# A change to a kernel

A Trainium2 kernel in raw Bass. Each change is traced through the code before it is run; then its result is given, and at the end why.

## The inputs

The reference program's inputs, by name, type and shape:

~~~text
x: float32 [4, 512, 128]
ctx_1024: float32 [4, 77, 128]
mask_SxS_bc0: bool [512, 512]
mask_BxS2_if0: int32 [4, 77]
L0_xattn_Wq: float32 [128, 128]
L0_xattn_Wk: float32 [128, 128]
L0_xattn_Wv: float32 [128, 128]
L0_xattn_hist_W: float32 [128, 256]
L0_xattn_hist_b: float32 [256]
L0_xattn_hist_ln_g: float32 [256]
L0_xattn_hist_ln_b: float32 [256]
L0_xattn_ctx_W1: float32 [256, 64]
L0_xattn_ctx_b1: float32 [64]
L0_xattn_ctx_W2: float32 [64, 1]
L0_xattn_ctx_b2: float32 [1]
L0_xattn_kg_W1: float32 [256, 128]
L0_xattn_kg_b1: float32 [128]
L0_xattn_kg_ln_g: float32 [128]
L0_xattn_kg_ln_b: float32 [128]
L0_xattn_kg_W2: float32 [128, 144]
L0_xattn_kg_b2: float32 [144]
L0_xattn_proj_W: float32 [128, 128]
L0_xattn_proj_b: float32 [128]
L0_ffn_Wfc_s: float32 [128, 512]
L0_ffn_bfc_s: float32 [512]
L0_ffn_Wproj_s: float32 [512, 128]
L0_ffn_bproj_s: float32 [128]
L0_ffn_Wr: float32 [128, 8]
L0_ffn_Wfc: float32 [8, 128, 512]
L0_ffn_bfc: float32 [8, 512]
L0_ffn_Wproj: float32 [8, 512, 128]
L0_ffn_bproj: float32 [8, 128]
L1_xattn_Wk: float32 [128, 128]
L1_xattn_bk: float32 [128]
L1_xattn_Wv: float32 [128, 128]
L1_xattn_bv: float32 [128]
L1_xattn_Wq: float32 [128, 128]
L1_xattn_bq: float32 [128]
L1_xattn_Woff: float32 [80, 128]
L1_xattn_boff: float32 [80]
L1_xattn_Wo: float32 [128, 128]
L1_xattn_bo: float32 [128]
L1_ffn_gate_w: float32 [8, 128]
L1_ffn_expert_bias: float32 [8]
L1_ffn_w1: float32 [8, 128, 352]
L1_ffn_w2: float32 [8, 352, 128]
L1_ffn_w3: float32 [8, 128, 352]
L2_xattn_wq: float32 [128, 128]
L2_xattn_wk: float32 [128, 128]
L2_xattn_wv: float32 [128, 128]
L2_xattn_wo: float32 [128, 128]
L2_ffn_W1: float32 [8, 128, 512]
L2_ffn_b1: float32 [8, 512]
L2_ffn_W2: float32 [8, 512, 128]
L2_ffn_b2: float32 [8, 128]
L2_ffn_Wr: float32 [128, 8]
L2_ffn_br: float32 [8]
L3_xattn_W_qkv: float32 [128, 384]
L3_xattn_W_proj: float32 [128, 128]
L3_xattn_b_proj: float32 [128]
L3_ffn_w_q: float32 [128, 1024]
L3_ffn_keys: float32 [8, 32, 2, 64]
L3_ffn_w_down: float32 [8192, 128]
L3_ffn_w_up: float32 [8192, 128]
~~~

## The kernel

This version passes the check below. Parts that the changes do not touch are left out, as marked.

~~~python
from contextlib import ExitStack
import numpy as np
import concourse.bass as bass
from concourse import mybir
ALU = mybir.AluOpType
ACT = mybir.ActivationFunctionType
F32 = mybir.dt.float32
F32R = mybir.dt.float32r
BF16 = mybir.dt.bfloat16
U32 = mybir.dt.uint32
I32 = mybir.dt.int32
U8 = mybir.dt.uint8
AX_X = mybir.AxisListType.X
P = 128
B, T, D = 4, 512, 128
NT = T // P
S2 = 77
H, HD = 16, 8
EPS = 1e-5
SCALE = HD ** -0.5
NK = 5
E = 8
HID = 512
HID1 = 352
CH1 = [(0, 128), (128, 128), (256, 96)]
R = 103
# ... lines 27 to 39 stand in the diff
        self.eng, self.sem, self.n = eng, sem, 0
    def link(self, ins):
        self.n += 1
        ins.then_inc(self.sem, 1)
        self.eng.wait_ge(self.sem, self.n)
def build(nc, A, out, stop_after=99):
    with ExitStack() as ctx:
        used = [0]
        def sb(name, shape, dt=F32):
            used[0] += int(np.prod(shape[1:])) * (1 if dt == U8 else 4)
            return ctx.enter_context(nc.sbuf_tensor(name, shape, dt))
        def sem(name):
            return ctx.enter_context(nc.semaphore(name))
        ps = ctx.enter_context(nc.psum_tensor("ps", [P, 8, 512], F32))
# ... lines 54 to 82 left out
        ws1 = sb("ws1", [P, HID]); ws2 = sb("ws2", [P, 4, D]); bs0 = sb("bs0", [P, D])
        b1_0 = sb("b1_0", [P, E + 1, 4]); b1_2 = sb("b1_2", [P, E, 4])
        wide1 = sb("wide1", [P, E, HID]); wide2 = sb("wide2", [P, E, 4, D]); b2_rows = sb("b2_rows", [P, E, D])
        gated1 = sb("gated1", [P, E, HID1]); gated3 = sb("gated3", [P, E, HID1]); gated2 = sb("gated2", [P, E, 3, D])
# ... lines 87 to 89 left out
        keep = sb("keep", [RI, RT, T], U8)
# ... lines 91 to 96 left out
        lenb = sb("lenb", [P, 2])
        x_all = sb("x_all", [P, B, NT, D])
        stats16 = sb("stats16", [P, NTT, 6]); mv16 = sb("mv16", [P, NTT, 2]); rstd16 = sb("rstd16", [P, NTT])
        glog = sb("glog", [P, NTT, E]); gsel = sb("gsel", [P, NTT, E])
        gtop = sb("gtop", [P, NTT, 8]); gidx = sb("gidx", [P, NTT, 8], U32); gidf = sb("gidf", [P, NTT, 2])
        hot = sb("hot", [P, 2, NTT, E]); picked = sb("picked", [P, 2, NTT, E])
        hot_bf = sb("hot_bf", [P, NTT + 1, E], BF16); place = sb("place", [P, NTT, E])
        slot_f = sb("slot_f", [P, 2, NTT]); slot_i = sb("slot_i", [P, 2, NTT], I32)
        gval = sb("gval", [P, 2, NTT]); gs = sb("gs", [P, NTT]); gr = sb("gr", [P, NTT])
        before_bf = sb("before_bf", [P, P], BF16); ones_bf = sb("ones_bf", [P, P], BF16)
        region = sb("region", [P, E]); step_k = sb("step_k", [P, E]); upto = sb("upto", [P, E, E])
        iota_n = sb("iota_n", [P, NBLK])
# ... lines 109 to 115 stand in the diff
            n = int(np.prod(shape))
            v = arena[0:rows, at[0]:at[0] + n]
            at[0] += n
            assert at[0] <= ARENA, at[0]
            if dt is not F32:
                v = v.bitcast(dt)
            names = "abcd"[:len(shape)]
            if len(shape) > 1:
                v = v.rearrange(f"p ({' '.join(names)}) -> p {' '.join(names)}",
                                **{n_: s for n_, s in zip(names, shape)})
            return v
        done = sem("done")
        ln_stats = sem("ln_stats"); ln_mean = sem("ln_mean"); ln_rstd = sem("ln_rstd")
        ln_xn = sem("ln_xn"); ln_turned = sem("ln_turned"); ln_xnT = sem("ln_xnT")
        x_new = sem("x_new")
        dve_chain = sem("dve_chain"); act_chain = sem("act_chain"); pool_chain = sem("pool_chain")
        x_in = sem("x_in"); x_out = sem("x_out"); batch_in = sem("batch_in")
        loop_sems = [ln_stats, ln_mean, ln_rstd, ln_xn, ln_turned, ln_xnT, x_new, dve_chain,
                     act_chain, pool_chain, x_in, x_out, batch_in]
        def lsem(name):
            s = sem(name)
            loop_sems.append(s)
            return s
# ... lines 139 to 146 stand in the diff
        histw = carve(2 * D)
        histb = carve(2 * D, rows=S2); histg = carve(2 * D, rows=S2); histlb = carve(2 * D, rows=S2)
        cw1 = carve(2, 64); cb1 = carve(64, rows=S2); cw2 = carve(64, rows=S2); cb2 = carve(1, rows=S2)
        kw1 = carve(2, D); kb1 = carve(D, rows=B); kg = carve(D, rows=B); kb = carve(D, rows=B)
        kw2 = carve(H * 9); kb2 = carve(H * 9, rows=B)
        eh = carve(B, 2 * D, rows=S2); ehT = carve(B, 2, S2)
        hst = carve(B, 6, rows=S2); hmv = carve(B, 2, rows=S2); hrs = carve(B, rows=S2)
        aw1 = carve(B, 64, rows=S2); aws = carve(B, rows=S2); awt = carve(S2, rows=B); awn = carve(S2, rows=B)
        sm = carve(4, rows=B); awc = carve(B, rows=S2); ccT = carve(2, B)
        kh = carve(D, rows=B); khT = carve(B); kst = carve(6, rows=B); kmv = carve(2, rows=B)
        krs = carve(1, rows=B); kp = carve(H, 9, rows=B); kmx = carve(H, rows=B)
        wqt = carve(8, D); keyd = carve(8, 2 * PKN)
# ... lines 159 to 167 left out
        assert at[0] + NT * T // 4 + 6 <= ARENA, at[0]
        xs_d = nc.dram_tensor("xs_d", (SLOTS, D), F32, kind="Internal").ap()
        ys_d = nc.dram_tensor("ys_d", (SLOTS, D), F32, kind="Internal").ap()
        def load_wide(sp, group, up, down, bias):
            wcount[group] += 16 * (E + 2)
            sp.dma_start(wide1[:, :, :], A[up].rearrange("e d h -> d e h")).then_inc(W[group], 16)
            for e in range(E):
                sp.dma_start(wide2[:, e, :, :], A[down][e].rearrange("(c p) d -> p c d", p=P)).then_inc(W[group], 16)
            sp.dma_start(b2_rows[:, :, :], A[bias].rearrange("(a e) d -> a e d", a=1).to_broadcast([P, E, D])).then_inc(W[group], 16)
        p_const = sem("p_const"); p_pe = sem("p_pe"); p_dve = sem("p_dve"); p_act = sem("p_act")
        p_dvec = sem("p_dvec"); p_pool = sem("p_pool"); p_poolc = sem("p_poolc")
        p_far = sem("p_far"); p_kk = sem("p_kk"); p_flag = sem("p_flag"); p_end = sem("p_end")
        with nc.Block() as block:
            @block.sync
            def _(sp):
                def ld(group, dst, src):
                    wcount[group] += 16
                    sp.dma_start(dst, src).then_inc(W[group], 16)
                row = lambda v, n: v.rearrange("(a n) -> a n", a=1).to_broadcast([n, v.shape[0]])
                ld("kgen", ctx_sb, A["ctx_1024"].rearrange("b s d -> s b d"))
                ld("kgen", histw, A["hist_W"])
                ld("kgen", histb, row(A["hist_b"], S2))
                ld("kgen", histg, row(A["hist_ln_g"], S2))
                ld("kgen", histlb, row(A["hist_ln_b"], S2))
                ld("kgen", cw1, A["ctx_W1"].rearrange("(c p) n -> p c n", p=P))
                ld("kgen", cb1, row(A["ctx_b1"], S2))
                ld("kgen", cw2, row(A["ctx_W2"], S2))
                ld("kgen", cb2, row(A["ctx_b2"], S2))
                ld("kgen", kw1, A["kg_W1"].rearrange("(c p) n -> p c n", p=P))
                ld("kgen", kb1, row(A["kg_b1"], B))
                ld("kgen", kg, row(A["kg_ln_g"], B))
                ld("kgen", kb, row(A["kg_ln_b"], B))
                ld("kgen", kw2, A["kg_W2"])
                ld("kgen", kb2, row(A["kg_b2"], B))
                ld("p3", wqt, A["w_qT"].rearrange("(c p) d -> p c d", p=P))
                ld("attn0", wq0, A["Wq0"]); ld("attn0", wk0, A["Wk0"])
                ld("attn0", wv0, A["Wv0"]); ld("attn0", wp0[:, :], A["Wp0"])
                ld("attn0", pb0[:, :], row(A["bp0"], P))
                sp.wait_ge(p_const, 1)
                for t in range(RT):
                    lo, hi = max(0, R * t - 1), min(T, R * t + R + 1)
                    o = lo - (R * t - 1)
                    ld("keep", keep[o:o + hi - lo, t, :], A["mask"][lo:hi, :])
                ld("keep", mask_in, A["mask"].rearrange("(t p) n -> p t n", p=P))
                for t in range(RT):
                    n = min(R, T - R * t)
                    ld("keep", maskq[0:n, t, :], A["mask"][R * t:R * t + n, :])
                ld("misc", m77, A["mask2"].rearrange("(a b) s -> a b s", a=1).to_broadcast([P, B, S2]))
                for i, d in enumerate(wa):
                    for n in "qkvo":
                        ld("misc", d[n][:, :], A[f"w{n}{i + 1}"])
                ld("misc", woff[:, :], A["Woff"]); ld("misc", boff1[:, :], row(A["boff"], P))
                ld("misc", bq1[:, :], A["bq1"].rearrange("(n a) -> n a", a=1))
                ld("misc", bk1[:, :], A["bk1"].rearrange("(n a) -> n a", a=1))
                ld("misc", bv1[:, :], row(A["bv1"], P)); ld("misc", bo1[:, :], row(A["bo1"], P))
                ld("misc", bo3[:, :], row(A["bo3"], P))
                for i, n in enumerate(("Wr0", "Wr1", "Wr2")):
                    ld("misc", gw[:, i, :], A[n])
                ld("misc", gb[:, 0, :], row(A["eb1"], P)); ld("misc", gb[:, 1, :], row(A["br2"], P))
                ld("ffn0", ws1[:, :], A["Wfc_s"])
                ld("ffn0", ws2[:, :, :], A["Wproj_s"].rearrange("(c p) d -> p c d", p=P))
                ld("ffn0", b1_0[:, :, :], A["bfc"])
# ... lines 230 to 248 stand in the diff
                                                    pattern=pattern, channel_multiplier=mult))
                ch.link(nc.gpsimd.tensor_copy(ident_bf[:, :], ident[:, :]))
                ch.link(nc.gpsimd.memset(quadmask[:, :], 1.0))
                select(quadmask[:, :], ALU.is_ge, 0.0, 0, [[-32, 4]], 1)
                select(quadmask[:, :], ALU.is_ge, 0.0, 31, [[32, 4]], -1)
                ch.link(nc.gpsimd.memset(sel24, 0.0))
                select(sel24, ALU.not_equal, 1.0, -24, [[-32, 4]], 1)
                ch.link(nc.gpsimd.memset(first_row[:, :], 0.0))
                select(first_row[:, :], ALU.not_equal, NEG, 0, [[0, 1]], 1)
                ch.link(nc.gpsimd.memset(far_q[:, :], 0.0))
                select(far_q[:, :], ALU.is_ge, NEG, 0, [[-1, P + 2]], 1)
# ... lines 260 to 265 left out
            def _(pool):
                ch = Chain(pool, p_poolc)
                ch.link(nc.gpsimd.memset(zrow[:, :], 0.0))
# ... lines 269 to 274 left out
                ch.link(nc.gpsimd.memset(keep[:, :, :], 1))
                nc.gpsimd.memset(neghalf[:, :], -0.5).then_inc(p_const, 1)
                ch.link(nc.gpsimd.memset(keyd, 0.0))
                for c in range(8):
                    p_, hp = c // 4, c % 4
                    for u in range(2):
                        pool.dma_start(keyd[64 * u:64 * u + 64, c, PKN * u:PKN * u + PKN],
                                       A["keysT"][2 * hp + u, p_]).then_inc(W["last"], 16)
# ... lines 283 to 296 left out
                fl = dict(allow_small_or_imprecise_dtypes=True)
# ... lines 298 to 308 left out
                ch.link(nc.gpsimd.iota(region[:, :], [[CAP, E]], base=0, channel_multiplier=0, **fl))
                ch.link(nc.gpsimd.iota(step_k[:, :], [[BLK, E]], base=0, channel_multiplier=0, **fl))
                ch.link(nc.gpsimd.iota(iota_n[:, :], [[1, NBLK]], base=0, channel_multiplier=0, **fl))
# ... lines 312 to 321 left out
            def _(pe):
                pe.wait_ge(p_const, 2)
                pe.wait_ge(W["kgen"], wcount["kgen"])
# ... lines 325 to 368 left out
                pe.wait_ge(W["p3"], wcount["p3"])
                pe.wait_ge(W["last"], 16 * 16)
# ... lines 371 to 382 left out
            def _(dve):
# ... lines 384 to 401 left out
                for b in range(B):
                    src = ps[:, 3 + b // 2, (b % 2) * 256:(b % 2) * 256 + 256]
                    last = nc.vector.tensor_copy(ehT[:, b, :, :], src.rearrange("p (c s) -> p c s", c=2)[:, :, 0:S2])
                last.then_inc(p_dve, 1)
                dve.wait_ge(p_pe, 4)
                nc.vector.tensor_tensor(aw1, ps[0:S2, 5, 0:B * 64].rearrange("p (b n) -> p b n", b=B),
                                        cb1.unsqueeze(1).to_broadcast([S2, B, 64]), ALU.add).then_inc(p_dve, 1)
                dve.wait_ge(p_act, 2)
                ch.link(nc.vector.tensor_tensor(aw1, aw1, cw2.unsqueeze(1).to_broadcast([S2, B, 64]), ALU.mult))
# ... lines 411 to 431 left out
                nc.vector.tensor_tensor(kp, kp, kmx.unsqueeze(2).to_broadcast([B, H, 9]), ALU.subtract)\
# ... lines 433 to 436 left out
                nc.vector.tensor_tensor(kp, kp, kmx.unsqueeze(2).to_broadcast([B, H, 9]), ALU.mult)\
# ... lines 438 to 443 left out
                dve.wait_ge(W["misc"], wcount["misc"])
# ... lines 445 to 450 left out
                for gg in range(4):
                    for dx in range(3):
                        dst = kk[:, gg * 3 + dx, :].rearrange("b (r q) -> b r q", r=4)[:, :, 0:24]
                        last = nc.vector.tensor_copy(dst.rearrange("b r (y d) -> b r y d", y=3),
                                                     kp4[:, gg, :, :, dx].unsqueeze(3).to_broadcast([B, 4, 3, HD]))
                last.then_inc(p_kk, 1)
                dve.wait_ge(p_pe, 13)
                nc.vector.tensor_copy(wcol[:, :, :], ps[:, 6, 0:12 * B].rearrange("p (n b) -> p n b", n=12))
                dve.wait_ge(W["attn0"], wcount["attn0"])
# ... lines 460 to 467 left out
                dve.wait_ge(W["keep"], wcount["keep"])
# ... lines 469 to 473 left out
                dve.wait_ge(W["keep"], wcount["keep"])
                nc.vector.tensor_scalar(keep[:, :, :], keep[:, :, :], -1.0, 1.0, ALU.mult, ALU.add)
# ... lines 476 to 511 left out
        osb = carve(NT, H, HD + 1); den = carve(NT, H); num = carve(NT, D); tmp = carve(NT, D)
# ... lines 513 to 518 left out
        at[0] = branch
        HG = 4
        NG = H // HG
        ofq = carve(NT, H * NK)
        hat = carve(3, HG, NK, S2)
        hsc = carve(HG, NK, S2)
        hw = carve(HG, NK, S2)
        psc = carve(H, NK); pmx = carve(H)
        aTs = carve(2, HG, P, rows=S2)
        at[0] = branch + NT * H * NK
        offs = carve(NT, H * NK); off_i = carve(NT, H * NK, dt=I32); off_t = carve(NT, H * NK)
        at[0] = 0
# ... lines 531 to 537 stand in the diff
        hs = carve(4, T)
        at[0] = 3 * NTT * D
        yg = carve(4, 2, D)
        at[0] = 0
        sims = carve(16, PKN); eqk = carve(16, PKN); kmax = carve(16); kidx = carve(16)
        eid = carve(8); eidi = carve(8, dt=I32); esc = carve(8); dots = carve(8); hv = carve(8)
        rows_g = carve(PKH, 2 * D); junk = carve(D)
        rows_in = sem("rows_in"); scattered = sem("scattered"); gathered = [sem(f"gathered{i}") for i in range(4)]
        b_ready = lsem("b_ready")
        q0_mm = lsem("q0_mm"); q0_sb = lsem("q0_sb")
        m = {n: lsem("m_" + n) for n in ("stats", "mean", "rstd", "xn", "turn", "xnT", "log", "max", "exp", "hot", "place",
                                         "slot", "diff", "ediff", "scaled", "bmap", "T", "xT", "w", "up", "act",
                                         "gated", "down", "y", "sup", "sact", "sdown", "sadd", "added", "x0", "x1", "x2",
# ... lines 551 to 557 left out
        i1 = {n: lsem("i1_" + n) for n in ("nmm", "nsb", "ne", "q", "qsb", "k", "ksb", "kc", "kmr", "km", "amm", "amax",
                                           "mz", "mt", "q3m", "bmm", "exp", "pv", "osb", "e", "ee", "num", "turn")}
# ... lines 560 to 562 left out
        with nc.Fori(0, B) as b:
# ... lines 564 to 581 left out
            with nc.If(causal >= 1):
                with nc.Block() as block:
# ... lines 584 to 588 left out
                    def _(sp):
                        sp.wait_ge(i1["turn"], 1)
# ... lines 591 to 600 left out
                    def _(pe):
# ... lines 602 to 642 left out
                        def scores(gg, r):
# ... lines 644 to 650 left out
                            for t, o in ((0, 0), (1, 512), (3, 896), (2, 1024)):
# ... lines 652 to 654 left out
                                w_ = min(n_, P + 2)
                                mm = nc.tensor.matmul(at_(o, w_), ident_bf[:, :], far_k[:, 0:w_], start=False, stop=True)
# ... lines 657 to 694 left out
                        pe.wait_ge(i1["num"], 1)
                        for t in range(NT):
                            mm = nc.tensor.transpose(ps[:, 0, t * P:t * P + P], num[:, t, :], ident[:, :])
# ... lines 698 to 736 left out
                    def _(dve):
# ... lines 738 to 753 left out
                        def near_scores(t):
# ... lines 755 to 757 left out
                            for q_, k_, c in PAIRS:
                                ins = nc.vector.tensor_tensor(prod[:, n:n + c, :], ks[:, k_:k_ + c, :],
                                                              ps[:, s + q_, 0:P].unsqueeze(1).to_broadcast([P, c, D]), ALU.mult)
# ... lines 761 to 765 left out
                            ch.link(nc.vector.tensor_tensor(p2, nearw, near_dots.unsqueeze(1).to_broadcast([P, 2, 9, H]), ALU.mult))
# ... lines 767 to 819 left out
                        nc.vector.tensor_tensor(e01, e01, mA.unsqueeze(2).to_broadcast([P, NT, 2, H]), ALU.subtract)\
# ... lines 821 to 827 left out
                        wide = lambda v: v.unsqueeze(3).to_broadcast([P, NT, H, HD])
                        ch.link(nc.vector.tensor_tensor(four(tmp), v9[:, :, :, 0:HD], wide(e01[:, :, 0, :]), ALU.mult))
                        ch.link(nc.vector.tensor_tensor(four(num), osb[:, :, :, 0:HD], four(tmp), ALU.add))
                        ch.link(nc.vector.tensor_tensor(four(tmp), four(vm), wide(e01[:, :, 1, :]), ALU.mult))
                        ch.link(nc.vector.tensor_tensor(num, num, tmp, ALU.add))
                        nc.vector.tensor_tensor(four(num), four(num), wide(den), ALU.mult).then_inc(i1["num"], 1)
                clear_sems(loop_sems)
            with nc.Else():
# ... lines 836 to 859 left out
                with nc.Fori(0, H) as h:
                    with nc.Block() as block:
                        @block.vector
                        def _(dve):
# ... lines 864 to 888 left out
                            for t in range(RT):
# ... lines 890 to 892 left out
                                nc.vector.tensor_tensor(sc[0:RI, t % 2, 1:T + 1], ps[0:RI, t % 2, :], keep[:, t, :], ALU.mult)\
# ... lines 894 to 942 left out
                        def _(act):
                            for t in range(RT):
                                act.wait_ge(i0["m"], t + 1)
                                nc.scalar.activation(pr[0:R, t % 2, :], pr[0:R, t % 2, :], ACT.Exp, bias=mx[0:R, t:t + 1],
# ... lines 947 to 960 left out
            with nc.Block() as block:
# ... lines 962 to 967 left out
                def _(dve):
# ... lines 969 to 971 left out
                    nc.vector.tensor_tensor(x_all[:, bass.ds(b, 1), :, :].rearrange("p a t d -> p (a t) d"), x[:, :, :],
                                            pb0[:, :].unsqueeze(1).to_broadcast([P, NT, D]), ALU.add)
            clear_sems(loop_sems)
        xa = x_all[:, :, :, :].rearrange("p b t d -> p (b t) d")
        def moe(n):
            gated = n == 1
            chunks = CH1 if gated else [(c * P, P) for c in range(4)]
            NC = len(chunks)
            act_fn = (ACT.Gelu_apprx_tanh, ACT.Silu, ACT.Relu)[n]
            xt = lambda t: xnT_all[:, t // NT, t % NT * P:t % NT * P + P]
            with nc.Block() as block:
                @block.sync
                def _(sp):
                    def load(i):
                        r = sp.value_load(bmap[0:1, 1, i:i + 1], min_val=0, max_val=SLOTS - BLK)
                        if i >= 3:
                            sp.wait_ge(m["T"], i - 2)
                        sp.dma_start(xb[:, i % 3, :, :], xs_d[bass.ds(r, BLK), :].rearrange("(p c) d -> p c d", c=2))\
                            .then_inc(m[f"x{i % 3}"], 16)
                    def store(i):
                        r = sp.value_load(bmap[0:1, 1, i:i + 1], min_val=0, max_val=SLOTS - BLK)
                        sp.wait_ge(m["y"], i + 1)
                        sp.dma_start(ys_d[bass.ds(r, BLK), :].rearrange("(p c) d -> p c d", c=2), yb[:, i % 2, :, :])\
                            .then_inc(m[f"ys{i % 2}"], 16)
                    sp.wait_ge(m["bmap"], 1)
                    if n == 0:
                        sp.wait_ge(W["zero"], wcount["zero"])
                    sp.wait_ge(scattered, 16 * 2 * NTT * (n + 1))
                    for i in range(3):
                        load(i)
                    for i in range(NBLK):
                        if i + 3 < NBLK:
                            load(i + 3)
                        store(i)
                    if n == 0:
                        load_wide(sp, "ffn2", "W1", "W2", "b2")
                @block.gpsimd
                def _(pool):
# ... lines 1010 to 1017 left out
                    if n == 0:
                        pool.wait_ge(W["zero"], wcount["zero"])
                    for t in range(NTT):
                        for j in range(2):
# ... lines 1022 to 1024 left out
                            pool.indirect_dma_start(out=xs_d, in_=src[:, t, :], in_offset=None,
                                                    out_offset=bass.IndirectOffsetOnAxis(ap=slot_i[:, j, t:t + 1], axis=0))\
                                .then_inc(scattered, 16)
                    for i in range(2):
                        pool.wait_ge(m[f"ys{i}"], 16 * len(range(i, NBLK, 2)))
                    for t in range(NTT):
                        if t >= 4:
                            pool.wait_ge(m["added"], t - 3)
                        for j in range(2):
                            pool.indirect_dma_start(out=yg[:, t % 4, j, :], out_offset=None, in_=ys_d,
# ... lines 1035 to 1037 left out
                def _(dve):
# ... lines 1039 to 1050 left out
                    def route():
                        wide = lambda v: v.unsqueeze(2).to_broadcast([P, NTT, E])
                        bias = lambda i: gb[:, i:i + 1, :].to_broadcast([P, NTT, E])
# ... lines 1054 to 1056 left out
                        if n == 2:
                            ch.link(nc.vector.tensor_tensor(glog[:, :, :], lg, bias(1), ALU.add))
                        else:
                            ch.link(nc.vector.tensor_copy(glog[:, :, :], lg))
                        if gated:
# ... lines 1062 to 1069 left out
                            ch.link(nc.vector.tensor_tensor(gsel[:, :, :], glog[:, :, :], bias(0), ALU.add))
# ... lines 1071 to 1079 left out
                        for j in range(2):
                            nc.vector.tensor_tensor(hot[:, j, :, :], iota_e[:, :].unsqueeze(1).to_broadcast([P, NTT, E]),
# ... lines 1082 to 1086 left out
                    def slots():
                        dve.wait_ge(m["place"], 1)
                        pl = ps[:, 6, 0:NTT * E].rearrange("p (t e) -> p t e", t=NTT)
                        ch.link(nc.vector.tensor_tensor(place[:, :, :], pl, region[:, :].unsqueeze(1).to_broadcast([P, NTT, E]),
# ... lines 1091 to 1096 left out
                    def weigh():
                        if gated:
# ... lines 1099 to 1103 left out
                            for q in range(B):
                                qs = slice(NT * q, NT * q + NT)
                                g = lambda j: gval[:, j, qs].unsqueeze(2).to_broadcast([P, NT, D])
# ... lines 1107 to 1111 left out
                    def block_map():
                        cnt = ps[:, 6, NTT * E:NTT * E + E]
                        ch.link(nc.vector.tensor_tensor(over[:, :, :], cnt.unsqueeze(2).to_broadcast([P, E, E]),
                                                        step_k[:, :].unsqueeze(1).to_broadcast([P, E, E]), ALU.is_gt))
                        ch.link(nc.vector.tensor_reduce(nblk[:, :], over[:, :, :], AX_X, ALU.add))
                        ch.link(nc.vector.tensor_tensor(over[:, :, :], upto[:, :, :],
                                                        nblk[:, :].unsqueeze(1).to_broadcast([P, E, E]), ALU.mult))
                        ch.link(nc.vector.tensor_reduce(cum[:, :], over[:, :, :], AX_X, ALU.add))
                        ch.link(nc.vector.tensor_tensor(past[:, :, 0:E - 1], cum[:, 0:E - 1].unsqueeze(1).to_broadcast([P, NBLK, E - 1]),
                                                        iota_n[:, :].unsqueeze(2).to_broadcast([P, NBLK, E - 1]), ALU.is_le))
                        ch.link(nc.vector.tensor_tensor(pastn[:, :, 0:E - 1], past[:, :, 0:E - 1],
                                                        nblk[:, 0:E - 1].unsqueeze(1).to_broadcast([P, NBLK, E - 1]), ALU.mult))
# ... lines 1124 to 1126 left out
                        ch.link(nc.vector.tensor_scalar(ahead[:, :], ahead[:, :], float(BLK), None, ALU.mult))
                        ch.link(nc.vector.tensor_scalar(bmap_f[:, 1, :], bmap_f[:, 0, :], float(CAP), None, ALU.mult))
                        ch.link(nc.vector.tensor_tensor(bmap_f[:, 1, :], bmap_f[:, 1, :], ahead[:, :], ALU.add))
                        nc.vector.tensor_copy(bmap[:, :, :], bmap_f[:, :, :]).then_inc(m["bmap"], 1)
                        dve.wait_ge(m["bmap"], 1)
                    def gate_values():
                        dve.wait_ge(m["ediff"], 1)
                        ch.link(nc.vector.tensor_scalar(gr[:, :], gs[:, :], 1.0, None, ALU.add))
                        ch.link(nc.vector.reciprocal(gval[:, 0, :], gr[:, :]))
                        ch.link(nc.vector.tensor_tensor(gval[:, 1, :], gval[:, 0, :], gs[:, :], ALU.mult))
                    def shared():
                        for q in range(B):
                            dve.wait_ge(m["sdown"], q + 1)
                            y = ps[:, 5 if q % 2 else 0, :].rearrange("p (t d) -> p t d", t=NT)
                            ch.link(nc.vector.tensor_tensor(x_all[:, q, :, :], x_all[:, q, :, :], y, ALU.add))
                            nc.vector.tensor_tensor(x_all[:, q, :, :], x_all[:, q, :, :],
# ... lines 1143 to 1162 stand in the diff
                        for c, (lo, w) in enumerate(chunks):
                            u = NC * i + c
                            dve.wait_ge(m["act"], u + 1)
                            nc.vector.tensor_tensor(hT[0:w, i % 2, c, :], hT[0:w, i % 2, c, :], ps[0:w, 1 + u % 4, BLK:2 * BLK],
                                                    ALU.mult).then_inc(m["gated"], 1)
                    def result(i, one):
                        dve.wait_ge(m["down"], i + 1)
                        if i >= 2:
                            dve.wait_ge(m[f"ys{i % 2}"], 16 * (i // 2))
                        y = ps[:, 5 + i % 2, 0:BLK].rearrange("p (c d) -> p c d", c=2)
                        if gated:
                            nc.vector.tensor_copy(yb[:, i % 2, :, :], y).then_inc(m["y"], 1)
                        else:
                            nc.vector.tensor_tensor(yb[:, i % 2, :, :], y, b2_rows[:, one, :].to_broadcast([P, 2, D]), ALU.add)\
# ... lines 1177 to 1188 left out
                                ins.then_inc(m["added"], 1)
                    norms()
                    route()
                    if gated:
                        weigh()
                    slots()
                    if not gated:
                        weigh()
                    block_map()
                    if n == 0:
                        shared()
# ... lines 1200 to 1214 stand in the diff
                def _(pe):
                    def shared(q):
                        def up(q):
                            for c in range(4):
                                if q:
                                    pe.wait_ge(m["sact"], 4 * (q - 1) + c + 1)
                                nc.tensor.matmul(bnk(1 + c), ws1[:, c * P:c * P + P], xnT_all[:, q, :], start=True, stop=True)\
                                    .then_inc(m["sup"], 1)
                        if q == 0:
                            up(0)
                        if q + 1 < B:
# ... lines 1226 to 1229 left out
                        for t in range(NT):
                            for c in range(4):
                                mm = nc.tensor.matmul(ps[:, 5 if q % 2 else 0, t * P:t * P + P], hs[:, c, t * P:t * P + P],
                                                      ws2[:, c, :], start=c == 0, stop=c == 3)
# ... lines 1234 to 1242 left out
                    def turn(i):
                        pe.wait_ge(m[f"x{i % 3}"], 16 * (i // 3 + 1))
                        if i >= 2:
                            pe.wait_ge(m["xT"], i - 1)
                        elif n == 0:
                            pe.wait_ge(m["sadd"], B)
                        for c in range(2):
                            mm = nc.tensor.transpose(ps[:, 7 * (i % 2), c * P:c * P + P], xb[:, i % 3, c, :], ident[:, :])
                        mm.then_inc(m["T"], 1)
                    def up(i):
                        pe.wait_ge(m["w"], i + 1)
                        pe.wait_ge(m["xT"], i + 1)
                        for c, (lo, w) in enumerate(chunks):
                            u = NC * i + c
# ... lines 1257 to 1270 stand in the diff
                        if i >= 2:
                            pe.wait_ge(m["y"], i - 1)
# ... lines 1273 to 1279 stand in the diff
                            pe.wait_ge(m["xnT"], q - 1)
                        for t in range(NT * q, NT * q + NT):
                            pe.wait_ge(m["xn"], t + 1)
                            mm = nc.tensor.transpose(ps[:, 5 + q % 2, t % NT * P:t % NT * P + P], xn_all[:, t, :], ident[:, :])
                        mm.then_inc(m["turn"], 1)
                    for t in range(NTT):
                        pe.wait_ge(m["xnT"], t // NT + 1)
                        mm = nc.tensor.matmul(ps[:, 7, t * E:t * E + E], xt(t), gw[:, n, :], start=True, stop=True)
                    mm.then_inc(m["log"], 1)
                    if n == 0:
                        shared(0)
                    places()
                    if n == 0:
                        for q in range(1, B):
                            shared(q)
                    turn(0)
                    turn(1)
                    for i in range(NBLK):
                        up(i)
                        if i:
                            down(i - 1)
                        if i + 2 < NBLK:
                            turn(i + 2)
                    down(NBLK - 1)
                @block.scalar
                def _(act):
# ... lines 1306 to 1311 left out
                    if n == 0:
                        for q in range(B):
                            if q:
                                act.wait_ge(m["sdown"], q)
                            for c in range(4):
                                act.wait_ge(m["sup"], 4 * q + c + 1)
                                nc.scalar.activation(hs[:, c, :], bnk(1 + c), ACT.Gelu_apprx_tanh, bias=b1_0[:, 0, c:c + 1])\
# ... lines 1319 to 1321 left out
                        nc.scalar.activation(gs[:, :], gs[:, :], ACT.Exp).then_inc(m["ediff"], 1)
                    def turned(i):
                        act.wait_ge(m["T"], i + 1)
                        nc.scalar.copy(xT[:, i % 2, :], ps[:, 7 * (i % 2), 0:BLK]).then_inc(m["xT"], 1)
                    turned(0)
                    turned(1)
                    for i in range(NBLK):
                        if i >= 2:
                            act.wait_ge(m["down"], i - 1)
                        for c, (lo, w) in enumerate(chunks):
                            act.wait_ge(m["up"], NC * i + (c + 1 if gated else c // 2 * 2 + 2))
                            if gated:
# ... lines 1334 to 1340 stand in the diff
        def attention_loop(i):
            with nc.Fori(0, B) as b:
                with nc.Block() as block:
                    @block.gpsimd
                    def _(pool):
                        ch = Chain(pool, pool_chain)
                        norm_pool(nc, pool, ch, 0, ln_mean, ln_rstd, mv, rstd, neghalf)
                        if i == 0:
                                pool.wait_ge(s1["ix"], 1)
                                for u in range(NT * NG):
                                    t, hg = u // NG, u % NG
                                    if u >= 3:
                                        pool.wait_ge(s1["w"], u - 2)
                                    nc.gpsimd.tensor_tensor(
                                        hat[:, u % 3, :, :, :].rearrange("p h k j -> p (h k) j"),
                                        iota_j[:, :].unsqueeze(1).to_broadcast([P, HG * NK, S2]),
                                        ofq[:, t, hg * HG * NK:(hg + 1) * HG * NK].unsqueeze(2).to_broadcast([P, HG * NK, S2]),
# ... lines 1358 to 1365 left out
                    def _(sp):
                        if i == 3:
                            sp.wait_ge(x_new, NT)
                            sp.dma_start(out[bass.ds(b, 1)].rearrange("a (t p) d -> p (a t) d", p=P), x[:, :, :])\
                                .then_inc(x_out, 16)
                            sp.wait_ge(x_out, 16)
                    @block.vector
                    def _(dve):
# ... lines 1374 to 1378 left out
                        def project_rows(projected, count, bias):
                            dve.wait_ge(projected, count)
                            for t in range(NT):
                                y = ps[:, 7, t * P:t * P + P]
                                if bias is not None:
                                    ch.link(nc.vector.tensor_tensor(x[:, t, :], x[:, t, :], bias[:, :], ALU.add))
                                add_x(nc.vector.tensor_tensor(x[:, t, :], x[:, t, :], y, ALU.add))
                        def keys_values(i):
                            w = wa[i]
                            dve.wait_ge(a["proj"], 2)
                            if i == 0:
                                dve.wait_ge(W["misc"], wcount["misc"])
# ... lines 1391 to 1397 left out
                            nc.vector.tensor_tensor(kbd, kTx.unsqueeze(1).to_broadcast([P, H, S2]),
                                                    headmask[:, :].unsqueeze(2).to_broadcast([P, H, S2]), ALU.mult)\
                                .then_inc(a["kv"], 1)
                        def offsets():
# ... lines 1402 to 1404 left out
                            bc = lambda v: v.unsqueeze(1).to_broadcast([P, NT, H * NK])
                            ch.link(nc.vector.tensor_tensor(o3, pso, bc(boff1[:, :]), ALU.add))
                            ch.link(nc.vector.tensor_tensor(o3, o3, bc(ref_k[:, :, :].rearrange("p h k -> p (h k)")), ALU.add))
                            ch.link(nc.vector.tensor_tensor(o3, o3, loc[:, :].unsqueeze(2).to_broadcast([P, NT, H * NK]), ALU.add))
# ... lines 1409 to 1427 left out
                        def point_scores(u):
# ... lines 1429 to 1432 left out
                            nc.vector.tensor_tensor(hsc, hat[:, u % 3, :, :, :], s3.unsqueeze(2).to_broadcast([P, HG, NK, S2]),
# ... lines 1434 to 1439 left out
                            nc.vector.tensor_tensor(psc[:, hs, :], psc[:, hs, :], pmx[:, hs].unsqueeze(2).to_broadcast([P, HG, NK]),
                                                    ALU.subtract).then_inc(s1["shift"], 1)
                        def point_weights(u):
# ... lines 1443 to 1447 left out
                            nc.vector.tensor_tensor(hw, hat[:, u % 3, :, :, :],
                                                    psc[:, hs, :].unsqueeze(3).to_broadcast([P, HG, NK, S2]), ALU.mult)\
                                .then_inc(s1["w"], 1)
                        def sampled_out(t):
# ... lines 1452 to 1455 left out
                            nc.vector.tensor_tensor(ox.rearrange("p (h d) -> p h d", h=H),
                                                    ps[:, 0, 0:P].rearrange("p (h d) -> p h d", h=H),
                                                    srs.unsqueeze(2).to_broadcast([P, H, HD]), ALU.mult).then_inc(s1["osb"], 1)
# ... lines 1459 to 1470 left out
                        def soft(i, t):
                            n = t
                            dve.wait_ge(a["s"], n + 1)
                            for j, (h0, h1) in enumerate(HS):
# ... lines 1475 to 1478 left out
                                ins = nc.vector.tensor_tensor(sx[:, n % 2, h0:h1, :], s3, smx[:, h0:h1].unsqueeze(2)
# ... lines 1480 to 1482 left out
                        def attend(i, t):
# ... lines 1484 to 1492 left out
                            nc.vector.tensor_tensor(ox.rearrange("p (h d) -> p h d", h=H),
                                                    ps[:, 0, 0:P].rearrange("p (h d) -> p h d", h=H),
                                                    srs.unsqueeze(2).to_broadcast([P, H, HD]), ALU.mult).then_inc(a["osb"], 1)
# ... lines 1496 to 1503 left out
                        def product_keys():
                            for t in range(NT):
                                dve.wait_ge(k["sim"], t + 1)
                                s3 = ps[:, t % 2, :].rearrange("p (c n) -> p c n", c=16)
                                bc = lambda v: v.unsqueeze(2).to_broadcast([P, 16, PKN])
                                ch.link(nc.vector.tensor_reduce(kmax, s3, AX_X, ALU.max))
                                ch.link(nc.vector.tensor_tensor(eqk, s3, bc(kmax), ALU.is_ge))
                                ch.link(nc.vector.tensor_tensor(eqk, eqk, iota_k[:, :].unsqueeze(1).to_broadcast([P, 16, PKN]),
# ... lines 1512 to 1552 left out
                    def _(pe):
# ... lines 1554 to 1560 left out
                        def sampled_attention():
                            pe.wait_ge(W["misc"], wcount["misc"])
# ... lines 1563 to 1619 left out
                        def attention(i):
# ... lines 1621 to 1623 left out
                            def scores(t):
# ... lines 1625 to 1627 left out
                                for j, (h0, h1) in enumerate(HS):
# ... lines 1629 to 1681 left out
                    def _(act):
                        def sampled_attention():
                            act.wait_ge(a["proj"], 1)
                            nc.scalar.activation(qTx, bnk(0), ACT.Identity, bias=bq1[:, :]).then_inc(a["q"], 1)
                            def interpolation(u):
# ... lines 1687 to 1690 left out
                                nc.scalar.activation(v, v, ACT.Relu, bias=1.0, scale=-1.0).then_inc(s1["hat"], 1)
# ... lines 1692 to 1781 left out
def kernel(**inputs):
# ... lines 1783 to 1786 left out
    a = {k: _np.asarray(v) for k, v in inputs.items()}
# ... lines 1788 to 1792 left out
    arrays = {
# ... lines 1794 to 1800 left out
        "Wfc_s": a[F0 + "Wfc_s"], "Wproj_s": a[F0 + "Wproj_s"], "bproj_s": a[F0 + "bproj_s"],
        "Wr0": a[F0 + "Wr"], "Wfc": a[F0 + "Wfc"], "bfc": cols(_np.concatenate([a[F0 + "bfc_s"][None], a[F0 + "bfc"]])), "Wproj": a[F0 + "Wproj"], "bproj": a[F0 + "bproj"],
# ... lines 1803 to 1807 left out
        "W1": a[F2 + "W1"], "b1": cols(a[F2 + "b1"]), "W2": a[F2 + "W2"], "b2": a[F2 + "b2"], "Wr2": a[F2 + "Wr"], "br2": a[F2 + "br"],
# ... lines 1809 to 1815 left out
    feed, A = {}, {}
    for name, v in arrays.items():
        v = c(v)
        feed[f"in_{name}"] = v
        A[name] = nc.dram_tensor(f"in_{name}", v.shape, _mybir.dt.from_np(v.dtype), kind="ExternalInput").ap()
# ... lines 1821 to 1823 left out
~~~

## The check

Each version is built for the chip and then run in the instruction-level simulator with its race detector on. The run must end, and the outputs must be finite and agree with the reference within bounds. A version can fail by a data race, a semaphore race, a deadlock, NaN or inf, wrong values, a read of memory that it has not written, or a refusal by the build. The simulator fills memory that was never written with NaN and refuses most reads of bytes that still belong to an earlier tile. The race detector takes semaphore waits and drains, with what follows from them, as order. Queue order serves between TensorE's matmuls and transposes, except in the row-tile case below; on another engine it does not order a compute instruction's write after an earlier compute instruction's read, whatever the distance. It also counts as data races, when nothing orders them, two engines on one PSUM bank and 32-partition quadrant, reads included; two matmuls from different row tiles of one tiling mode into one bank and quadrant; and two Pool instructions in which different Q7 cores both read or both write the same 16 partitions, the cores being counted from each operand's start partition. A wait on an engine's compute instruction covers its earlier compute instructions. Most reads of SBUF or PSUM bytes last written under another tensor's name are refused, padding included.

## Change 1, to the kernel above

~~~diff
--- before.py
+++ after.py
@@ -27,13 +27,14 @@
 RT = -(-T // R)
 RI = R + 2
 NEG = -1e30
-ARENA = 13200
+ARENA = 14400
 STOP = 99
 NTT = B * NT
 CAP = 2048
 BLK = 256
 NBLK = 23
-SLOTS = (E - 1) * CAP + NBLK * BLK
+SLOTS = E * CAP + 16 * BLK
+ZW = 1280
 PKH, PKN, PKD = 8, 32, 64
 class Chain:
     def __init__(self, eng, sem):
@@ -109,7 +110,7 @@
         over = sb("over", [P, E, E]); nblk = sb("nblk", [P, E]); cum = sb("cum", [P, E])
         past = sb("past", [P, NBLK, E]); pastn = sb("pastn", [P, NBLK, E])
         bmap_f = sb("bmap_f", [P, 2, NBLK]); ahead = sb("ahead", [P, NBLK]); bmap = sb("bmap", [P, 2, NBLK], I32)
-        zrow = sb("zrow", [P, D])
+        zrow = sb("zrow", [P, ZW])
         arena = sb("arena", [P, ARENA])
         at = [0]
         def carve(*shape, rows=P, dt=F32):
@@ -139,8 +140,12 @@
         W = {k: sem("w_" + k) for k in ("attn0", "misc", "ffn0", "ffn1", "ffn2", "last", "kgen", "keep", "p3", "x", "zero")}
         wcount = {k: 0 for k in W}
         def clear_sems(sems):
-            for s in sems:
-                nc.gpsimd.sem_clear(s)
+            nums = sorted(s.num for s in sems)
+            first = 0
+            for i, n in enumerate(nums):
+                if i + 1 == len(nums) or nums[i + 1] != n + 1:
+                    nc.gpsimd.sem_clear(range(nums[first], n + 1))
+                    first = i + 1
             nc.all_engine_barrier()
         at[0] = 0
         ctx_sb = carve(B, D, rows=S2)
@@ -230,19 +235,20 @@
                 ld("ffn0", bs0[:, :], row(A["bproj_s"], P))
                 ld("ffn0", b1_2[:, :, :], A["b1"])
                 ld("x", x_all[:, :, :, :], A["x"].rearrange("b (t p) d -> p b t d", p=P))
-                for s, n in wcount.items():
-                    if n:
-                        sp.wait_ge(W[s], n)
-                for scratch in (xs_d, ys_d):
-                    wcount["zero"] += 16
-                    sp.dma_start(scratch.rearrange("(p a) d -> p a d", p=P), zrow[:, :].unsqueeze(1).to_broadcast([P, SLOTS // P, D]))\
-                        .then_inc(W["zero"], 16)
+                needed = dict(wcount)
                 load_wide(sp, "ffn0", "Wfc", "Wproj", "bproj")
                 ld("ffn1", gated1[:, :, :], A["w1"].rearrange("e d h -> d e h"))
                 ld("ffn1", gated3[:, :, :], A["w3"].rearrange("e d h -> d e h"))
                 for e in range(E):
                     ld("ffn1", gated2[:, e, 0:2, :], A["w2"][e, 0:256].rearrange("(c p) d -> p c d", p=P))
                     ld("ffn1", gated2[0:96, e, 2, :], A["w2"][e, 256:HID1])
+                for scratch in (xs_d, ys_d):
+                    wcount["zero"] += 16
+                    sp.dma_start(scratch.rearrange("(p a b) d -> p a (b d)", p=P, b=ZW // D), zrow[:, :].unsqueeze(1).to_broadcast([P, SLOTS * D // P // ZW, ZW]))\
+                        .then_inc(W["zero"], 16)
+                for s, n in needed.items():
+                    if n:
+                        sp.wait_ge(W[s], n)
             def p_consts(ch):
                 def select(out_, op, fill, base, pattern, mult):
                     ch.link(nc.gpsimd.affine_select(out=out_, in_=out_, compare_op=op, fill=fill, base=base,
@@ -531,7 +537,7 @@
         xn_all = carve(NTT, D); xnT_all = carve(B, T)
         xsc = carve(NTT, D)
         xb = carve(3, 2, D); xT = carve(2, BLK)
-        w1s = carve(2, 2 * HID1); w2s = carve(2, 4, D); b1s = carve(2, 4)
+        w1s = carve(3, 2 * HID1); w2s = carve(3, 4, D); b1s = carve(3, 4)
         hT = carve(2, 4, BLK)
         yb = carve(2, 2, D)
         at[0] = 2 * NTT * D
@@ -1143,20 +1149,20 @@
                                                     bs0[:, :].unsqueeze(1).to_broadcast([P, NT, D]), ALU.add).then_inc(m["sadd"], 1)
                     def weights(i):
                         e = dve.value_load(bmap[0:1, 0, i:i + 1], min_val=0, max_val=E - 1)
-                        if i >= 2:
-                            dve.wait_ge(m["down"], i - 1)
+                        if i >= 3:
+                            dve.wait_ge(m["down"], i - 2)
                         one = bass.ds(e, 1)
                         if gated:
-                            nc.vector.tensor_copy(w1s[:, i % 2, 0:HID1], gated1[:, one, :].rearrange("p a h -> p (a h)"))
-                            nc.vector.tensor_copy(w1s[:, i % 2, HID1:], gated3[:, one, :].rearrange("p a h -> p (a h)"))
-                            nc.vector.tensor_copy(w2s[:, i % 2, 0:2, :], gated2[:, one, 0:2, :].rearrange("p a c d -> p (a c) d"))
-                            nc.vector.tensor_copy(w2s[0:96, i % 2, 2, :], gated2[0:96, one, 2, :].rearrange("p a d -> p (a d)"))\
+                            nc.vector.tensor_copy(w1s[:, i % 3, 0:HID1], gated1[:, one, :].rearrange("p a h -> p (a h)"))
+                            nc.vector.tensor_copy(w1s[:, i % 3, HID1:], gated3[:, one, :].rearrange("p a h -> p (a h)"))
+                            nc.vector.tensor_copy(w2s[:, i % 3, 0:2, :], gated2[:, one, 0:2, :].rearrange("p a c d -> p (a c) d"))
+                            nc.vector.tensor_copy(w2s[0:96, i % 3, 2, :], gated2[0:96, one, 2, :].rearrange("p a d -> p (a d)"))\
                                 .then_inc(m["w"], 1)
                         else:
                             b1 = b1_0[:, 1:, :] if n == 0 else b1_2[:, :, :]
-                            nc.vector.tensor_copy(b1s[:, i % 2, :], b1[:, one, :].rearrange("p a c -> p (a c)"))
-                            nc.vector.tensor_copy(w1s[:, i % 2, 0:HID], wide1[:, one, :].rearrange("p a h -> p (a h)"))
-                            nc.vector.tensor_copy(w2s[:, i % 2, :, :], wide2[:, one, :, :].rearrange("p a c d -> p (a c) d"))\
+                            nc.vector.tensor_copy(b1s[:, i % 3, :], b1[:, one, :].rearrange("p a c -> p (a c)"))
+                            nc.vector.tensor_copy(w1s[:, i % 3, 0:HID], wide1[:, one, :].rearrange("p a h -> p (a h)"))
+                            nc.vector.tensor_copy(w2s[:, i % 3, :, :], wide2[:, one, :, :].rearrange("p a c d -> p (a c) d"))\
                                 .then_inc(m["w"], 1)
                         return one
                     def gate_hidden(i):
@@ -1200,15 +1206,15 @@
                     if not gated:
                         gate_values()
                     dve.wait_ge(W[("ffn0", "ffn1", "ffn2")[n]], wcount[("ffn0", "ffn1", "ffn2")[n]])
-                    ones = [weights(0), weights(1)]
+                    ones = [weights(0), weights(1), weights(2)]
                     if gated:
                         gate_hidden(0)
                     for i in range(NBLK):
                         if gated and i + 1 < NBLK:
                             gate_hidden(i + 1)
                         result(i, ones[i])
-                        if i + 2 < NBLK:
-                            ones.append(weights(i + 2))
+                        if i + 3 < NBLK:
+                            ones.append(weights(i + 3))
                     for t in range(NTT):
                         combine(t)
                 @block.tensor
@@ -1257,14 +1263,14 @@
                             if gated:
                                 if u >= 4:
                                     pe.wait_ge(m["gated"], u - 3)
-                                nc.tensor.matmul(ps[0:w, 1 + u % 4, 0:BLK], w1s[:, i % 2, lo:lo + w], xT[:, i % 2, :],
+                                nc.tensor.matmul(ps[0:w, 1 + u % 4, 0:BLK], w1s[:, i % 3, lo:lo + w], xT[:, i % 2, :],
                                                  start=True, stop=True)
-                                nc.tensor.matmul(ps[0:w, 1 + u % 4, BLK:2 * BLK], w1s[:, i % 2, HID1 + lo:HID1 + lo + w],
+                                nc.tensor.matmul(ps[0:w, 1 + u % 4, BLK:2 * BLK], w1s[:, i % 3, HID1 + lo:HID1 + lo + w],
                                                  xT[:, i % 2, :], start=True, stop=True).then_inc(m["up"], 1)
                             else:
                                 if i >= 2:
                                     pe.wait_ge(m["act"], NC * (i - 2) + c // 2 * 2 + 2)
-                                nc.tensor.matmul(ps[:, 1 + i % 2 * 2 + c // 2, c % 2 * BLK:c % 2 * BLK + BLK], w1s[:, i % 2, lo:lo + w],
+                                nc.tensor.matmul(ps[:, 1 + i % 2 * 2 + c // 2, c % 2 * BLK:c % 2 * BLK + BLK], w1s[:, i % 3, lo:lo + w],
                                                  xT[:, i % 2, :], start=True, stop=True).then_inc(m["up"], 1)
                     def down(i):
                         pe.wait_ge(m["gated" if gated else "act"], NC * (i + 1))
@@ -1273,7 +1279,7 @@
                         for t in range(2):
                             for c, (lo, w) in enumerate(chunks):
                                 mm = nc.tensor.matmul(ps[:, 5 + i % 2, t * P:t * P + P], hT[0:w, i % 2, c, t * P:t * P + P],
-                                                      w2s[0:w, i % 2, c, :], start=c == 0, stop=c == NC - 1)
+                                                      w2s[0:w, i % 3, c, :], start=c == 0, stop=c == NC - 1)
                         mm.then_inc(m["down"], 1)
                     for q in range(B):
                         if q >= 2:
@@ -1334,7 +1340,7 @@
                                 nc.scalar.activation(hT[0:w, i % 2, c, :], ps[0:w, 1 + (NC * i + c) % 4, 0:BLK], act_fn).then_inc(m["act"], 1)
                             else:
                                 nc.scalar.activation(hT[:, i % 2, c, :], ps[:, 1 + i % 2 * 2 + c // 2, c % 2 * BLK:c % 2 * BLK + BLK], act_fn,
-                                                     bias=b1s[:, i % 2, c:c + 1]).then_inc(m["act"], 1)
+                                                     bias=b1s[:, i % 3, c:c + 1]).then_inc(m["act"], 1)
                         if i + 2 < NBLK:
                             turned(i + 2)
             clear_sems(loop_sems)
~~~

### Trace

1. The diff, in order.
   - Constants: `ARENA` 13200 to 14400, `SLOTS` to `E * CAP + 16 * BLK`, new `ZW = 1280`.
   - `zrow` widens from [P, 128] to [P, 1280].
   - `clear_sems` clears runs of semaphore numbers instead of one at a time.
   - Prologue on SP: the waits over `wcount` become waits over the snapshot `needed`, placed after `load_wide(sp, "ffn0", ...)`, the `ffn1` loads and the zero DMAs. The zero DMAs get a new shape and also move behind the weight loads.
   - `w1s`, `w2s`, `b1s` get three slots.
   - `weights(i)` indexes `i % 3` and waits `down` from i = 3. Three weight sets are preloaded, then `weights(i + 3)` follows `result(i)`.
   - The readers in `up`, `down` and the ScalarE bias use `i % 3`.

2. Does the new `SLOTS` cover every block address? The old value is 7·2048 + 23·256 = 20224; the new one is 16384 + 4096 = 20480. A block at expert 7 starts at most at 14336 + 22·256 = 19968 and ends at 20224. The `max_val=SLOTS - BLK` bound is 20224, above 19968. This closes.

3. Zero DMA shape. SLOTS / 128 = 160 rows per partition group; `b=ZW // D` = 10, so a = 16. The source broadcast is `SLOTS * D // P // ZW` = 20480/1280 = 16, giving [128, 16, 1280] on both sides. `(b d)` is contiguous in DRAM, so the merge is legal. The source only repeats; the destination names each element once. With 128 partitions outermost, k = 16 and each engine has 8·16 runs of 5120 B, far below 65,535 descriptors even if each run were split.

4. Who writes `zrow` before the read? `ch.link(nc.gpsimd.memset(zrow[:, :], 0.0))` covers the full widened tensor, and the pool waits on it before the later `neghalf` memset that increments `p_const`. SP has `sp.wait_ge(p_const, 1)` ahead of the `keep` loads, so the zero DMAs still follow it. The other increment of `p_const` is not printed, but the `keep` loads rest on the same edge. In `moe`, both SP and Pool wait `W["zero"]` to its full count of 32 before touching scratch. This closes.

5. Arena size. The MoE carve sums: `xn_all` 2048, `xnT_all` 2048, `xsc` 2048 gives 6144; `xb` 768 gives 6912; `xT` 512 gives 7424; `w1s` 3·704 = 2112 gives 9536; `w2s` 3·512 gives 11072; `b1s` 12 gives 11084; `hT` 2048 gives 13132; `yb` 512 gives 13644. That is within 14400. SBUF growth is 4800 B for the arena plus 4608 B for `zrow`, 9408 B per partition. Many tensors are left out, so no total can be formed; a refusal for space remains a small, undecided risk.

6. `clear_sems`. With nums such as [5, 6, 7, 9]: i = 0 and 1 continue; i = 2 sees 9 ≠ 8 and clears range(5, 8), first = 3; i = 3 is the last and clears range(9, 10). Exactly the listed numbers are cleared, no `W` semaphore among them. The clears stay on Pool, followed by `nc.all_engine_barrier()`. Whether `sem_clear` takes a range is not shown by the code.

7. Three weight slots. First trips: `weights(0)`, `(1)`, `(2)` fill slots 0, 1, 2 with no wait. i = 3: slot 0 again, `dve.wait_ge(m["down"], 1)`, so `down(0)` is done. PE completes matmuls in order, so `up(0)` has read `w1s` slot 0. Middle: i = 10 waits `down` ≥ 8, that is `down(7)`, and 7 % 3 = 10 % 3 = 1. Last: i = 22 waits `down` ≥ 20, `down(19)`, slot 1 both times.
   ScalarE's read of `b1s[:, i % 3]` for block i − 3: `down(i-3)` waited `act` ≥ NC·(i − 2), so those activations are complete.

8. Can the deeper prefetch deadlock? `weights(i + 3)` needs `down` ≥ i + 1, which `result(i)` has already waited for. `up(i + 1)` needs `w` ≥ i + 2, filled after `result(i - 2)` at latest. For i = 22 no further weights are issued, and `ones` holds 23 entries. In the gated pass `gate_hidden(i + 1)` precedes `result(i)` and needs only `up(i + 1)`, whose weights are already there. This closes.
   `hT`, `xT` and the PSUM banks keep `i % 2` at writer and reader alike, with their old waits.

9. The moved waits in the prologue. `needed = dict(wcount)` is taken after the `x` load. At that point `ffn0` holds the DMAs for `ws1`, `ws2`, `b1_0`, `bs0`, `b1_2`: five, so 80. Then `load_wide(sp, "ffn0", ...)` adds `16 * (E + 2)` = 160 on the same `W["ffn0"]`: one for `wide1`, eight for `wide2`, one for `b2_rows`. Only after these are issued does SP run `sp.wait_ge(W[s], n)` with s = "ffn0", n = 80.
   Which increments meet 80? Fifteen DMAs, worth 240, may be in flight together. The Trainium skill, on DMA bandwidth and descriptors, states that completion is not FIFO per issuing engine and that when DMAs in flight share one semaphore, a later one's early engine completions can fill the count. So 80 may be reached with `ws2` or `b1_2` still partly unlanded.

10. Does an earlier wait order them? Before the change SP waited for 80 ahead of `load_wide`, so only the five DMAs could supply it. Now nothing between the five loads and the ten waits on `ffn0`. Waits on `kgen`, `attn0`, `misc`, `keep` and `p3` are for loads issued before the five and say nothing about it; the wait on `x` comes only after the wait on `ffn0` in the loop. The other entries of `needed` are at their final totals, since `load_wide` and the later `ld` calls touch only `ffn0` and `ffn1`; `ffn1` was zero in the snapshot and is skipped. `zero` is absent from it too. Hence `ffn0` is the single partial wait.

11. What rests on it later? PE's `shared` reads `ws1` and `ws2`, ScalarE reads `b1_0` and VectorE reads `bs0`. The printed lines of `shared` have no `ffn0` wait, and VectorE's wait for the full count comes only after `shared()`. Some lines are left out, so a data race there is likely but not settled. It would in any case be met after the prologue wait. On a typical schedule the data has long landed, so values would probably be right; the fault is in ordering.

12. Weighing. The slot rotation, arena, scratch shape and zeroing hold up. The fault met first is `sp.wait_ge(W["ffn0"], 80)` with 240 worth of increments outstanding, a wait different increments can meet on every schedule as far as ordering goes. It precedes any possible data race on `ws1`. The forecast is a semaphore race in the prologue, with SBUF space and the range form of the clear as lesser unknowns.

Verdict before the run: it fails with a semaphore race (chance of passing: 9 in 100).

### Result

The version failed with a semaphore race.

~~~text
SemaphoreRace: SP (I-151) waits for semaphore $116 w_ffn0 >= 80, which can be met by SP (I-110) (incremented it to 16), SP (I-111) (incremented it to 32), SP (I-112) (incremented it to 48), SP (I-113) (incremented it to 64), SP (I-114) (incremented it to 80) and also by SP (I-121) (incremented it to 176), SP (I-122) (incremented it to 192), SP (I-123) (incremented it to 208), SP (I-124) (incremented it to 224), SP (I-125) (incremented it to 240): on hardware the wait may pass after either.
~~~

## Trying a fix

Step 9 found this fault: `w_ffn0 >= 80` is met by I-110 to I-114, the five small loads, or by I-121 to I-125, in `load_wide`. Moving the small loads to `misc`, always awaited at its full count, separates them without a new semaphore.

~~~diff
--- before.py
+++ after.py
@@ -230,9 +230,9 @@
                     ld("misc", gw[:, i, :], A[n])
                 ld("misc", gb[:, 0, :], row(A["eb1"], P)); ld("misc", gb[:, 1, :], row(A["br2"], P))
-                ld("ffn0", ws1[:, :], A["Wfc_s"])
-                ld("ffn0", ws2[:, :, :], A["Wproj_s"].rearrange("(c p) d -> p c d", p=P))
-                ld("ffn0", b1_0[:, :, :], A["bfc"])
-                ld("ffn0", bs0[:, :], row(A["bproj_s"], P))
-                ld("ffn0", b1_2[:, :, :], A["b1"])
+                ld("misc", ws1[:, :], A["Wfc_s"])
+                ld("misc", ws2[:, :, :], A["Wproj_s"].rearrange("(c p) d -> p c d", p=P))
+                ld("misc", b1_0[:, :, :], A["bfc"])
+                ld("misc", bs0[:, :], row(A["bproj_s"], P))
+                ld("misc", b1_2[:, :, :], A["b1"])
                 ld("x", x_all[:, :, :, :], A["x"].rearrange("b (t p) d -> p b t d", p=P))
                 needed = dict(wcount)
~~~

`needed["ffn0"]` becomes 0 and is skipped; the later VectorE wait takes the full 160 of `load_wide`. SP still awaits the five small loads through the full `misc` count, which grows by 80, as do the other printed `misc` waits. No semaphore or SBUF byte is added. The remaining risks are a left-out wait with a fixed count and a second fault in the new slots or the range clear. Chance of passing: 85 in 100.

The patched version passed the check.

The pass confirms that parting the five loads from `load_wide` cures the fault; the patched version was not run on a chip. It gives up little: the printed `misc` waits on PE and VectorE now also cover five loads that they do not need. "always awaited at its full count" holds for the printed waits and guesses at the left-out ones. A semaphore of their own would serve as well, without that extra order.

## Why change 1 failed

The rule that decides is that a wait for a count proves the loads it is meant for only if no other increment can supply that count. An increment that the wait did not count is safe when it is ordered after the wait or after the counted ones. The increments of `load_wide` were ordered after neither. In the original kernel the wait loop stood before `load_wide`, which put them after the wait.

On a chip the wait could pass with `ws2` or `b1_2` unlanded. Whether values suffer is not run: the readers come only after the first layer's attention, and some of their lines are left out.

The trace in hindsight. The forecast was right. Step 9 decided it, with 80 against 240.

Step 10 is false in "nothing between the five loads and the ten waits on `ffn0`": there is one wait on `ffn0` in that loop, for 80, and ten `load_wide` DMAs. Nor is `zero` absent from `needed`: `wcount` holds every key of `W`, so its entry is there with the value 0 and `if n` skips it. Nor is `ffn2` at its final total: it is 0 in the snapshot, is skipped too, and grows only in the later `load_wide(sp, "ffn2", ...)`.

Step 8 is false in "needs only `up(i + 1)`": the printed gate code waits `m["act"]`, which itself follows `up`. It is also false that the PSUM banks all keep `i % 2`: in the gated pass the `up` banks are `1 + u % 4`, at writer and reader alike, and the change leaves them so.

Step 11's likely race on `ws1` rested on left-out lines. The patched version does not have it, since SP there waits for the whole `misc` count in the prologue.

The pass of the patched version settles for the checker the doubts on SBUF space in step 5 and on `sem_clear` with a range in step 6, since it keeps both.

To carry over. When waits are moved behind further DMA issues, compare each awaited count with the total then queued on that semaphore; a count below the total does not prove that the earlier loads have landed, unless the increments it leaves out are ordered after the wait or after the loads it counts. Where they are not, order them so, wait for the full total, or give the earlier loads a semaphore that the later DMAs do not increment.
